# A change to a kernel

A Trainium2 kernel in Tile. Each change is traced through the code before it is run; then its result is given, and at the end why.

## The inputs

From the reference program:

~~~python
kernel_name = 'mk_hybrid_d2_jaxref_r8_4ea434'
~~~

The reference program's inputs, by name, type and shape:

~~~text
L0_attn_a_x: float32 [2, 1024, 128]
L0_attn_a_qkv_w: float32 [384, 128]
L0_attn_a_qkv_b: float32 [384]
L0_attn_a_out_w: float32 [128, 128]
L0_attn_a_out_b: float32 [128]
L0_attn_b_W_in: float32 [256, 128]
L0_attn_b_b_in: float32 [256]
L0_attn_b_W_s: float32 [128, 128]
L0_attn_b_b_s: float32 [128]
L0_attn_b_W_o: float32 [128, 128]
L0_attn_b_b_o: float32 [128]
L0_ffn_w_gate: int32 [384, 128]
L0_ffn_w_up: int32 [384, 128]
L0_ffn_w_down: int32 [128, 384]
L1_attn_a_W_q: float32 [128, 128]
L1_attn_a_W_k: float32 [128, 128]
L1_attn_a_W_v: float32 [128, 128]
L1_attn_a_W_o: float32 [128, 128]
L1_attn_a_W_down_kv: float32 [128, 32]
L1_attn_a_W_up_k: float32 [32, 128]
L1_attn_a_W_up_v: float32 [32, 128]
L1_attn_b_in_proj_w: float32 [560, 128]
L1_attn_b_conv_w: float32 [128, 1, 4]
L1_attn_b_conv_b: float32 [128]
L1_attn_b_out_proj_w: float32 [128, 144]
L1_attn_b_ln_g: float32 [128]
L1_attn_b_ln_b: float32 [128]
L1_attn_b_gn_g: float32 [128]
L1_attn_b_gn_b: float32 [128]
L1_attn_b_A_log: float32 [128, 16]
L1_attn_b_D: float32 [128]
L1_ffn_w1_w: float32 [512, 128]
L1_ffn_w1_s: float32 [512]
L1_ffn_w2_w: float32 [512, 128]
L1_ffn_w2_s: float32 [512]
L1_ffn_h1_w: float32 [512, 512]
L1_ffn_h1_s: float32 [512]
L1_ffn_h2_w: float32 [512, 512]
L1_ffn_h2_s: float32 [512]
L1_ffn_w3_w: float32 [128, 512]
L1_ffn_w3_s: float32 [128]
~~~

## The kernel

This version passes the check below. Parts that the changes do not touch are left out, as marked.

~~~python
import math
from contextlib import ExitStack
import numpy as np
import concourse.bacc as bacc
import concourse.bass as bass
import concourse.tile as tile
from concourse import bass_utils, mybir
from concourse._compat import with_exitstack
from concourse.masks import make_identity
F32 = mybir.dt.float32
I32 = mybir.dt.int32
F32R = mybir.dt.float32r
BF16 = mybir.dt.bfloat16
AF = mybir.ActivationFunctionType
ALU = mybir.AluOpType
AX = mybir.AxisListType
B = 2
S = 1024
D = 128
P = 128
NT = S // P
H = 16
HD = 8
HALF = S // 2
FF0 = 384
FF1 = 512
DL = 32
DS = 16
KW = 4
EPS = 1e-5
QK_EPS = 1e-6
WIN = 8
LOWEST = -3.0e38
LEAD = 12
MAGIC = 0x5F3759DF
NQ, NKEY = 48, 64
BLOCKS = [(q0, min(NQ, HALF - q0), min(max(q0 - WIN, 0), HALF - NKEY)) for q0 in range(0, HALF, NQ)]
OFFSETS = sorted({q0 - k0 for q0, _, k0 in BLOCKS})
C_BIN, C_BS, C_CW, C_CB, C_LNG, C_LNB, C_GNG, C_GNB, C_D, C_ALOG, C_S1, C_S2, C_H1, C_H2 = (
    0, 2, 3, 7, 8, 9, 10, 11, 12, 13, 29, 33, 37, 41)
N_COLS = 45
R_QKVB, R_OUTB, R_BO, R_W3S = 0, 384, 512, 640
N_ROWS = 768
@with_exitstack
def network(ctx: ExitStack, tc: tile.TileContext, i: dict, out: bass.AP):
    nc = tc.nc
    const = ctx.enter_context(tc.tile_pool(name="const", bufs=1))
    work = ctx.enter_context(tc.tile_pool(name="work", bufs=2))
    small = ctx.enter_context(tc.tile_pool(name="small", bufs=2))
    psum = ctx.enter_context(tc.tile_pool(name="psum", bufs=2, space=bass.MemoryType.PSUM))
    serial = [0]
    def name(what):
        serial[0] += 1
        return f"{what}_{serial[0]}"
    def w4(shape, what):
        return work.tile(shape, F32, tag="w4", name=name(what), bufs=12)
    def w16(shape, what):
        return work.tile(shape, F32, tag="w16", name=name(what), bufs=4)
    def sm(shape, what, bufs=1):
        return small.tile(shape, F32, tag=what, name=name(what), bufs=bufs)
    def big(what):
        return psum.tile([P, 2, 512], F32, tag="big", name=name(what))
    def mid(what):
        return psum.tile([P, 512], F32, tag="mid", name=name(what))
    def acc(what):
        return psum.tile([P, 512], F32, tag="acc", name=name(what))
    def flat(t):
        return t.rearrange("p a b -> p (a b)")
    X = []
    for b in range(B):
        xb = const.tile([P, NT, D], F32, name=f"x_{b}")
        for g in range(2):
            nc.sync.dma_start(
                out=xb[:, 4 * g : 4 * g + 4, :],
                in_=i["x"][b, g * 512 : (g + 1) * 512].rearrange("(t p) d -> p t d", p=P),
            )
        X.append(xb)
    def load(key, shape, engine, dtype=F32):
        t = const.tile(shape, dtype, name=key)
        engine.dma_start(out=t, in_=i[key])
        return t
    w0a = load("w0a", [P, 512], nc.scalar)
    rows = const.tile([P, N_ROWS], F32, name="rows")
    nc.scalar.dma_start(out=rows, in_=i["rows"].partition_broadcast(P))
    cols = load("cols", [P, N_COLS], nc.scalar)
    w0i = work.tile([P, 9 * P], I32, tag="w16", name="w0i", bufs=4)
    nc.gpsimd.dma_start(out=w0i, in_=i["w0ffn"])
    w0b = load("w0b", [P, 512], nc.gpsimd)
    w1a = load("w1a", [P, 544], nc.gpsimd)
    w1up = load("w1up", [DL, 256], nc.gpsimd)
    w1f = load("w1ffn", [P, 5632], nc.sync)
    w1b = load("w1b", [P, 688], nc.gpsimd)
    w1bs = load("w1bs", [P, D], nc.gpsimd)
    w1g = load("w1g", [P, 192], nc.gpsimd)
    def col(c, n=1):
        return cols[:, c : c + n]
    ident = const.tile([P, P], F32, name="ident")
    make_identity(nc, ident)
    eps = const.tile([P, 1], F32, name="eps")
    nc.vector.memset(eps, EPS)
    band = const.tile([P, len(OFFSETS), NQ], F32, name="band")
# ... lines 102 to 110 left out
    m44 = const.tile([P, 4, 4], F32, name="m44")
# ... lines 112 to 114 left out
        base=0, channel_multiplier=1,
# ... lines 116 to 118 left out
        base=HD - 1, channel_multiplier=-1,
    )
    mask4 = const.tile([P, 4], F32, name="mask4")
    nc.vector.tensor_reduce(mask4, m44, AX.X, ALU.add)
    spare = {}
    for n in sorted({nq for _, nq, _ in BLOCKS}):
        spare[n] = const.tile([1, 2, NKEY], F32, name=f"spare_{n}")
        nc.vector.memset(spare[n], 0.0)
        nc.vector.memset(spare[n][:, :, n:], 1.0)
    unit = const.tile([1, H * (HD + 1)], F32, name="unit")
    nc.vector.memset(unit, 1.0)
    vds0 = []
    for k in range(3):
        vd = const.tile([P, H, HD + 1], F32, name=f"vd0_{k}")
        nc.vector.memset(vd, 1.0)
        vds0.append(vd)
    def rsqrt(var, n):
# ... lines 136 to 142 left out
        for _ in range(4):
# ... lines 144 to 146 left out
        return y
    def layernorm(x, what):
        st = sm([P, NT, 6], "ln_st")
        mv = sm([P, NT, 2], "ln_mv")
        for t in range(NT):
            nc.vector.bn_stats(st[:, t, :], x[:, t, :])
        for t in range(NT):
            nc.vector.bn_aggr(mv[:, t, :], st[:, t, :])
        rstd = rsqrt(mv[:, :, 1], NT)
        y = w4([P, NT, D], what)
        for t in range(NT):
            nc.vector.tensor_scalar(
                y[:, t, :], x[:, t, :], mv[:, t, 0:1], rstd[:, t : t + 1], ALU.subtract, ALU.mult
            )
        return y
    def transposed(x, write):
        for g in range(2):
            ps = mid("tr")
            for t in range(4):
                nc.tensor.transpose(ps[:, t * P : (t + 1) * P], x[:, 4 * g + t, :], ident)
            write(g, ps)
    def features(x, what):
        t = w4([P, S], what)
        def write(g, ps):
            if g:
                nc.vector.tensor_copy(t[:, 512:], ps)
            else:
                nc.scalar.copy(t[:, :512], ps)
        transposed(x, write)
        return t
    def project(w, x, rows_out=P, more=()):
        ps = big("proj")
        pairs = [(w, x), *more]
        for h in range(2):
            for n, (a, c) in enumerate(pairs):
                nc.tensor.matmul(
                    ps[:rows_out, h, :], a, c[:, h * 512 : (h + 1) * 512],
                    start=n == 0, stop=n == len(pairs) - 1,
                )
        return ps
    def to_tokens(pairs, write):
        for g in range(2):
            ps = mid("tok")
            for t in range(4):
                at = slice((4 * g + t) * P, (4 * g + t + 1) * P)
                for n, (a, w) in enumerate(pairs):
                    nc.tensor.matmul(
                        ps[:, t * P : (t + 1) * P], a[:, at], w,
                        start=n == 0, stop=n == len(pairs) - 1,
                    )
            write(g, ps.rearrange("p (t d) -> p t d", d=D))
    def add_to(x):
        def write(g, ps):
            xs = x[:, 4 * g : 4 * g + 4, :]
            nc.vector.tensor_tensor(xs, xs, ps, ALU.add)
        return write
    def masked(side, dst, ps, j):
        if side:
            nc.scalar.activation(dst, ps, AF.Copy, scale=mask4[:, j : j + 1])
        else:
            nc.vector.tensor_scalar(dst, ps, mask4[:, j : j + 1], None, ALU.mult)
    def row(r, n=NT):
        return rows[:, r : r + D].unsqueeze(1).to_broadcast([P, n, D])
    def dilated(b):
        x = X[b]
        xn = layernorm(x, "xn")
        nc.gpsimd.tensor_tensor(x, x, row(R_OUTB), ALU.add)
        xp = w4([P, 2, HALF], "xp")
        def write(g, ps):
            src = ps.rearrange("p (t r) -> p r t", r=2)
            dst = xp[:, :, g * 256 : (g + 1) * 256]
            if g:
                nc.vector.tensor_copy(dst, src)
            else:
                nc.scalar.copy(dst, src)
        transposed(xn, write)
        qk = [w4([P, 4, 256], "qk") for _ in range(2)]
        n2 = sm([P, 2, 4, 32], "n2")
        for r in range(2):
            for t in range(4):
# ... lines 227 to 265 left out
        oT = w4([P, S], "oT")
        oTr = oT.rearrange("p (t r) -> p r t", r=2)
        def scores(n, q0, nq, k0):
            pv = mid("v")
            for r in range(2):
# ... lines 271 to 298 left out
            return vd, pe
        def values(q0, nq, vd, pe):
            po = acc("av")
            w = HD + 1
            nc.tensor.matmul(
                po[:, : H * w], spare[nq].rearrange("o r q -> o (r q)"), unit,
                start=True, stop=False, skip_group_check=True,
            )
            for h in range(H):
                for r in range(2):
                    nc.tensor.matmul(
                        po[NKEY * r : NKEY * r + nq, h * w : (h + 1) * w],
                        pe[NKEY * r : NKEY * (r + 1), h, :nq], vd[NKEY * r : NKEY * (r + 1), h, :],
                        start=False, stop=True, skip_group_check=True,
                    )
            pn = po[:, : H * w].rearrange("p (h e) -> p h e", e=w)
            rden = sm([P, H], "rden0", 2)
            nc.vector.reciprocal(rden, pn[:, :, HD])
            ot = sm([P, H, HD], "ot", 2)
            nc.vector.tensor_tensor(
                ot, pn[:, :, :HD], rden.unsqueeze(2).to_broadcast([P, H, HD]), ALU.mult
            )
            ps = mid("oT")
            nc.tensor.transpose(ps[:, :P], ot.rearrange("p h e -> p (h e)"), ident)
            nc.scalar.copy(
                oTr[:, :, q0 : q0 + nq], ps[:, :P].rearrange("p (r q) -> p r q", r=2)[:, :, :nq]
            )
        held = None
        for n, (q0, nq, k0) in enumerate(BLOCKS):
            now = (q0, nq, *scores(n, q0, nq, k0))
            if held:
                values(*held)
            held = now
        values(*held)
        to_tokens([(oT, w0a[:, 384:512])], add_to(x))
    w0f = const.tile([P, 9 * P], F32, name="w0f")
    for c in range(3):
        nc.gpsimd.tensor_scalar(
            w0f[:, c * FF0 : (c + 1) * FF0], w0i[:, c * FF0 : (c + 1) * FF0], 1.0 / 127.0, None, ALU.mult
        )
    def ffn0(b):
        x = X[b]
        xT = features(layernorm(x, "xn"), "xT")
        h = w16([P, 3, S], "h")
        for c in range(3):
            pg = project(w0f[:, c * P : (c + 1) * P], xT)
            g = w4([P, S], "g")
            nc.scalar.activation(g, flat(pg), AF.Silu)
            pu = project(w0f[:, FF0 + c * P : FF0 + (c + 1) * P], xT)
            nc.vector.tensor_tensor(h[:, c, :], g, flat(pu), ALU.mult)
        to_tokens(
            [(h[:, c, :], w0f[:, 2 * FF0 + c * P : 2 * FF0 + (c + 1) * P]) for c in range(3)], add_to(x)
        )
    def recurrence(b):
        x = X[b]
        xn = layernorm(x, "xn")
        nc.gpsimd.tensor_tensor(x, x, xn, ALU.add)
        nc.gpsimd.tensor_tensor(x, x, row(R_BO), ALU.add)
        xT = features(xn, "xT")
        pg = project(w0b[:, 0:128], xT)
        g = w4([P, S], "gate")
        nc.scalar.activation(g, flat(pg), AF.Sigmoid, bias=col(C_BIN))
        pv = project(w0b[:, 128:256], xT)
        val = w4([P, S], "val")
        nc.vector.tensor_scalar(val, flat(pv), col(C_BIN + 1), None, ALU.add)
        a = w4([P, S], "a")
        nc.vector.tensor_scalar(a, g, -1.0, 1.0, ALU.mult, ALU.add)
        psv = project(w0b[:, 256:384], val)
        sv = w4([P, S], "sv")
        nc.scalar.activation(sv, flat(psv), AF.Tanh, bias=col(C_BS))
        bb = w4([P, S], "bb")
        nc.vector.tensor_tensor(bb, g, sv, ALU.mult)
        h = w4([P, S], "hs")
        nc.vector.tensor_tensor_scan(h, a, bb, 0.0, ALU.mult, ALU.add)
        to_tokens([(h, w0b[:, 384:512])], add_to(x))
    grow = const.tile([P, 2, S], F32, name="grow")
# ... lines 375 to 380 left out
    NU = 2 * S - P
    fix = const.tile([P, NU], F32, name="fix")
    nc.gpsimd.iota(
        fix, pattern=[[1, NU]], base=-(S - P), channel_multiplier=-1,
        allow_small_or_imprecise_dtypes=True,
    )
    nc.vector.tensor_scalar(fix, fix, 0.0, None, ALU.max)
    nc.scalar.activation(fix, fix, AF.Exp, scale=-0.02)
    wkv = const.tile([P, P], F32, name="wkv")
    nc.gpsimd.tensor_tensor(wkv, w1a[:, 128:256], w1a[:, 256:384], ALU.add)
    W = HD + 1
    vds = []
    for b in range(B):
        vd = const.tile([P, NT, (H - 1) * W + 32], F32, name=f"vd_{b}")
        nc.gpsimd.memset(vd, 1.0)
        vds.append(vd)
    ones = w4([32, S], "ones")
    nc.gpsimd.memset(ones, 1.0)
    dram = ctx.enter_context(tc.tile_pool(name="dram", bufs=1, space=bass.MemoryType.DRAM))
    NK = 34
    split = [
        [dram.tile([H, NK, S], F32, name=f"split_{b}_{k}") for k in range(4)] for b in range(B)
    ]
    for b in range(B):
        for k in (2, 3):
            nc.sync.dma_start(out=split[b][k][:, 32:34, :], in_=ones)
    def full_attention():
        def prepare(b):
            x = X[b]
            xT = features(layernorm(x, "xn"), "xT")
            def parts(ps, side, form, scale):
                t = w4([P, S], "scaled")
                nc.vector.scalar_tensor_tensor(
                    t, flat(ps), scale, grow[:, form ^ side ^ 1, :], ALU.mult, ALU.mult
                )
                hi = w4([P, S], "hi")
                nc.scalar.copy(hi.bitcast(F32R), t)
                lo = w4([P, S], "lo")
                nc.gpsimd.tensor_tensor(lo.bitcast(F32R), t, hi, ALU.subtract)
                dst = split[b][2 * side + form]
                for k, part in enumerate((hi, lo, hi, lo) if side else (hi, hi, lo, lo)):
                    nc.sync.dma_start(out=dst[:, 8 * k : 8 * k + 8, :], in_=part)
            pq = project(w1a[:, 0:128], xT)
            parts(pq, 0, 0, 1.0 / math.sqrt(D))
            pkv = project(wkv, xT)
            kv = w4([P, S], "kv")
            nc.vector.tensor_copy(kv, flat(pkv))
            pl = project(w1a[:, 512:544], kv, rows_out=DL)
            lat = w4([DL, S], "lat")
            nc.scalar.copy(lat, flat(pl[:DL]))
            pk = project(w1up[:, 0:128], lat)
            parts(pk, 1, 0, 1.0)
            parts(pq, 0, 1, 1.0 / math.sqrt(D))
            parts(pk, 1, 1, 1.0)
            def write(n, ps):
                v = vds[b][:, 4 * n : 4 * n + 4, : H * W].rearrange("p t (h e) -> p t h e", e=W)
                nc.vector.tensor_copy(v[:, :, :, :HD], ps.rearrange("p t (h e) -> p t h e", e=HD))
            to_tokens([(lat, w1up[:, 128:256])], write)
        held = {}
        def fetch(b, pair):
            t = w16([P, 2, 2, S], "qk")
            for form in range(2):
                for side in range(2):
                    n = NK if side else 32
                    for c in range(2):
                        nc.sync.dma_start(
                            out=t[64 * c : 64 * c + n, form, side, :],
                            in_=split[b][2 * side + form][2 * pair + c, :n],
                        )
            held[b, pair] = t, sm([P, 2, 2, NT], "m2", 3)
        def rows_of(t, form, side, c, n, at, cols):
            return t[64 * c : 64 * c + n, form, side, at : at + cols].bitcast(F32R)
        def maxima(b, pair, c, t, half):
            qk, m2 = held[b, pair]
            ps = mid("sc")
            nc.tensor.matmul(
                ps, rows_of(qk, 0, 0, c, 32, t * P, P), rows_of(qk, 0, 1, c, 32, half * 512, 512),
                start=True, stop=True,
            )
            junk = work.tile([P, 512], BF16, tag="junk", name=name("junk"), bufs=2)
            at = S - P - t * P + half * 512
            nc.vector.tensor_tensor_reduce(
                out=junk, in0=ps, in1=fix[:, at : at + 512], scale=1.0, scalar=LOWEST,
                op0=ALU.mult, op1=ALU.max, accum_out=m2[:, half, c, t : t + 1],
            )
        def shift(b, pair):
            qk, m2 = held[b, pair]
            m = sm([P, 2 * NT], "m", 2)
            nc.vector.tensor_tensor(
                m, m2[:, 0].rearrange("p c t -> p (c t)"), m2[:, 1].rearrange("p c t -> p (c t)"),
                ALU.max,
            )
            ps = mid("mT")
            nc.tensor.transpose(ps[: 2 * NT, :P], m, ident)
            hl = sm([2 * NT, 2, P], "mhl", 2)
            nc.scalar.activation(hl[:, 0, :].bitcast(F32R), ps[: 2 * NT, :P], AF.Copy, scale=-1.0)
            nc.vector.scalar_tensor_tensor(
                hl[:, 1, :].bitcast(F32R), ps[: 2 * NT, :P], -1.0, hl[:, 0, :],
                ALU.mult, ALU.subtract,
            )
            for form in (1, 0):
                for c in range(2):
                    for part in range(2):
                        r = 64 * c + 32 + part
                        nc.sync.dma_start(
                            out=qk[r : r + 1, form, 0, :].rearrange("o (t n) -> o t n", n=P),
                            in_=hl[NT * c : NT * c + NT, part, :],
                        )
        def weights(b, pair, kb, c, half):
            qk, _ = held[b, pair]
            sc = flat(big("sc"))
            q0 = half * 512
            d = min(max(kb * P - q0, 0), 512)
            cuts = [(1, 0, d, 0), (0, d, 512 - d, d)]
            diagonal = q0 <= kb * P < q0 + 512
            if diagonal:
                cuts.append((1, d, P, 512))
            for form, at, n, to in cuts:
                if n:
                    nc.tensor.matmul(
                        sc[:, to : to + n], rows_of(qk, form, 1, c, NK, kb * P, P),
                        rows_of(qk, form, 0, c, NK, q0 + at, n), start=True, stop=True,
                    )
            n = 512 + P * diagonal
            pe = w4([P, S], "pe")
            nc.scalar.activation(pe[:, :n], sc[:, :n], AF.Exp)
            if diagonal:
                here, there = pe[:, d : d + P], pe[:, 512 : 512 + P]
                nc.gpsimd.affine_select(
                    out=here, in_=here, pattern=[[1, P]], compare_op=ALU.is_ge, fill=0.0,
                    base=0, channel_multiplier=-1,
                )
                nc.gpsimd.affine_select(
                    out=there, in_=there, pattern=[[-1, P]], compare_op=ALU.is_ge, fill=0.0,
                    base=-1, channel_multiplier=1,
                )
                nc.gpsimd.tensor_tensor(here, here, there, ALU.add)
            return pe
        sums, outs = {}, {}
        def values(b, pair, kb, pes):
            if kb == 0:
                sums[b, pair] = acc("o")
            po = sums[b, pair]
            for k, pe in enumerate(pes):
                at = (2 * pair + k // 2) * W
                nc.tensor.matmul(
                    po[32 * k : 32 * k + 32, :], vds[b][:, kb, at : at + 32], pe[:, :512],
                    start=kb == 0, stop=kb == NT - 1,
                )
            if kb == NT - 1:
                finish(b, pair)
        def finish(b, pair):
            po = sums.pop((b, pair))
            if pair == 0:
                outs[b] = w4([P, NT, D], "att")
            o = outs[b]
            ev = w4([P, 512], "ev")
            nc.scalar.copy(ev, po)
            ps = mid("oT")
            for t in range(4):
                nc.tensor.transpose(ps[:, t * P : (t + 1) * P], ev[:, t * P : (t + 1) * P], ident)
            pt = ps.rearrange("p (t k e) -> p t k e", t=4, k=4)
            rden = sm([P, 4, 4], "rden", 2)
            nc.vector.reciprocal(rden, pt[:, :, :, HD])
            for half in range(2):
                dst = o[:, 4 * half : 4 * half + 4, 16 * pair : 16 * pair + 16]
                nc.vector.tensor_tensor(
                    dst.rearrange("p t (c e) -> p t c e", e=HD), pt[:, :, half::2, :HD],
                    rden[:, :, half::2].unsqueeze(3).to_broadcast([P, 4, 2, HD]), ALU.mult,
                )
            if pair == 7:
                for half in range(2):
                    ps = mid("oTT")
                    for t in range(4):
                        nc.tensor.transpose(
                            ps[:, t * P : (t + 1) * P], o[:, 4 * half + t, :], ident
                        )
                    oT = w4([P, 512], "oT")
                    nc.scalar.copy(oT, ps)
                    ps = mid("tok")
                    for t in range(4):
                        nc.tensor.matmul(
                            ps[:, t * P : (t + 1) * P], oT[:, t * P : (t + 1) * P],
                            w1a[:, 384:512], start=True, stop=True,
                        )
                    add_to(X[b])(half, ps.rearrange("p (t d) -> p t d", d=D))
        pairs = [(b, pair) for b in range(B) for pair in range(8)]
        units = [
            (at, c, t, half)
            for at in pairs for c in range(2) for t in range(NT) for half in range(2)
        ]
        def ahead(n):
            for _ in range(n):
                if not units:
                    return
                at, *u = units.pop(0)
                if at not in held:
                    if at[1] == 0 and at[0]:
                        prepare(at[0])
                    fetch(*at)
                maxima(*at, *u)
                if not units or units[0][0] != at:
                    shift(*at)
        prepare(0)
        ahead(32 + LEAD)
        late = None
        for at in pairs:
            for kb in range(NT):
                pes = []
                for k in range(4):
                    ahead(1)
                    pes.append(weights(*at, kb, k // 2, k % 2))
                if late:
                    values(*late)
                late = (*at, kb, pes)
        values(*late)
    w3 = w1f[:, 5120:].rearrange("p (k d) -> p k d", d=D)
    nc.gpsimd.tensor_tensor(w3, w3, row(R_W3S, 4), ALU.mult)
    def ffn1(b):
        x = X[b]
        xT = features(layernorm(x, "xn"), "xT")
        h0 = w16([P, 4, S], "h0")
        for c in range(4):
            p1 = project(w1f[:, c * P : (c + 1) * P], xT)
            t = w4([P, S], "silu")
            nc.scalar.activation(t, flat(p1), AF.Silu, scale=col(C_S1 + c))
            p2 = project(w1f[:, FF1 + c * P : FF1 + (c + 1) * P], xT)
            nc.vector.scalar_tensor_tensor(
                h0[:, c, :], flat(p2), col(C_S2 + c), t, ALU.mult, ALU.mult
            )
        for base, scale in ((1024, C_H1), (3072, C_H2)):
            h1 = w16([P, 4, S], "h1")
            for c in range(4):
                pairs = [
                    (w1f[:, base + k * FF1 + c * P : base + k * FF1 + (c + 1) * P], h0[:, k, :])
                    for k in range(4)
                ]
                ps = project(*pairs[0], more=pairs[1:])
                nc.scalar.activation(h1[:, c, :], flat(ps), AF.Gelu, scale=col(scale + c))
            h0 = h1
        to_tokens(
            [(h0[:, k, :], w1f[:, 5120 + k * P : 5120 + (k + 1) * P]) for k in range(4)], add_to(x)
        )
    A = const.tile([P, DS], F32, name="A")
    nc.scalar.activation(A, col(C_ALOG, DS), AF.Exp)
    nc.vector.tensor_scalar(A, A, -1.0, None, ALU.mult)
    gmean = const.tile([P, 8, 16], F32, name="gmean")
# ... lines 628 to 630 left out
        base=0, channel_multiplier=1,
# ... lines 632 to 634 left out
        base=15, channel_multiplier=-1,
    )
    gm = gmean.rearrange("p a b -> p (a b)")
    cmean = const.tile([P, 4, 32], F32, name="cmean")
# ... lines 639 to 641 left out
    pick2 = const.tile([2 * 32, 2, 32], F32, name="pick2")
    nc.vector.memset(pick2, 1.0)
    nc.gpsimd.affine_select(
        out=pick2, in_=pick2, pattern=[[32, 2], [1, 32]], compare_op=ALU.is_equal, fill=0.0,
        base=0, channel_multiplier=-1,
    )
    pick = const.tile([2 * 32, 32], F32R, name="pick")
    nc.vector.tensor_tensor(pick, pick2[:, 0, :], pick2[:, 1, :], ALU.add)
    def state_space(b):
        x = X[b]
        u = layernorm(x, "xn")
        nc.gpsimd.tensor_tensor(x, x, u, ALU.add)
        hn = layernorm(u, "hn")
        hT = w4([P, S], "hT")
        def write(g, ps):
            nc.vector.tensor_scalar(
                hT[:, g * 512 : (g + 1) * 512], ps, col(C_LNG), col(C_LNB), ALU.mult, ALU.add
            )
        transposed(hn, write)
        px = project(w1b[:, 0:128], hT)
        xs = w16([P, KW - 1 + S], "xs")
        nc.gpsimd.memset(xs[:, : KW - 1], 0.0)
        nc.vector.tensor_copy(xs[:, KW - 1 :], flat(px))
        pz = project(w1b[:, 128:256], hT)
        zs = w4([P, S], "zs")
# ... lines 667 to 687 left out
        nc.scalar.activation(e, e, AF.Exp, scale=-1.0)
# ... lines 689 to 697 left out
        def row_of(n):
            ps = big("row")
            for half in range(2):
                nc.tensor.matmul(
                    ps[:, half, :], pick[:, n : n + 1].to_broadcast([4 * DS, P]),
                    bc[:, half * 512 : (half + 1) * 512].bitcast(F32R), start=True, stop=True,
                )
            return flat(ps)
# ... lines 706 to 731 left out
        for half in range(2):
# ... lines 733 to 736 left out
        for half in range(2):
# ... lines 738 to 747 left out
        nc.vector.tensor_tensor(gv, gv, mv[:, 1:2], ALU.add)
        pv = mid("gv")
        nc.tensor.matmul(pv[:, 0:1], gm, gv, start=True, stop=True)
        gr = rsqrt(pv[:, 0:1], 1)
        nc.vector.tensor_tensor(gr, gr, col(C_GNG), ALU.mult)
        nc.vector.tensor_scalar(y, y, gmu, gr, ALU.subtract, ALU.mult)
        nc.vector.scalar_tensor_tensor(y, y, col(C_GNB), zs, ALU.add, ALU.mult)
        to_tokens([(y, w1b[:, 560:688]), (ss, w1bs), (hT, w1b[:, 384:512])], add_to(x))
    def store(b):
        for g in range(2):
            nc.sync.dma_start(
                out=out[b, g * 512 : (g + 1) * 512].rearrange("(t p) d -> p t d", p=P),
                in_=X[b][:, 4 * g : 4 * g + 4, :],
            )
    for stage in (dilated, ffn0, recurrence, ffn0):
        for b in range(B):
            stage(b)
    full_attention()
    ffn1(0)
    state_space(0)
    ffn1(1)
    state_space(1)
    ffn1(0)
    ffn1(1)
    for b in range(B):
        store(b)
def _stacked(w):
    n, m = w.shape[0] // P, w.shape[1]
    return w.reshape(n, P, m).transpose(1, 0, 2).reshape(P, n * m)
def _columns(v):
    return v.reshape(-1, P).T
def _grouped(w):
    out = np.zeros((w.shape[0], 4, 32), w.dtype)
    out[:, :, :4] = w.reshape(-1, 4, 4).transpose(0, 2, 1)
    return out.reshape(-1, P)
def kernel(**v):
    v = {k: np.asarray(a) for k, a in v.items()}
# ... lines 785 to 816 left out
    ins = {
        k: nc.dram_tensor(f"in_{k}", a.shape, mybir.dt.from_np(a.dtype), kind="ExternalInput").ap()
        for k, a in given.items()
    }
    out = nc.dram_tensor("out", (B, S, D), F32, kind="ExternalOutput").ap()
    with tile.TileContext(nc) as tc:
        network(tc, ins, out)
    r = bass_utils.run_bass_kernel_spmd(nc, [{f"in_{k}": a for k, a in given.items()}], core_ids=[0])
    return r.results[0]["out"]
~~~

## The check

Each version is built for the chip and then run in the instruction-level simulator with its race detector on. The run must end, and the outputs must be finite and agree with the reference within bounds. A version can fail by a data race, a semaphore race, a deadlock, NaN or inf, wrong values, a read of memory that it has not written, or a refusal by the build. The simulator fills memory that was never written with NaN and refuses most reads of bytes that still belong to an earlier tile. Tile gives a tile its slot at its first write; tiles of one tag take their slots in the order in which the code first writes them, while other ready work may be reordered; a deadlock over slots is found when the kernel is built.

## Change 1, to the kernel above

~~~diff
--- before.py
+++ after.py
@@ -32,6 +32,8 @@
 WIN = 8
 LOWEST = -3.0e38
 LEAD = 12
+ORDER = "m0m1d2m3mtv"
+NSC, NS1 = 3, 3
 MAGIC = 0x5F3759DF
 NQ, NKEY = 48, 64
 BLOCKS = [(q0, min(NQ, HALF - q0), min(max(q0 - WIN, 0), HALF - NKEY)) for q0 in range(0, HALF, NQ)]
@@ -45,25 +47,29 @@
 def network(ctx: ExitStack, tc: tile.TileContext, i: dict, out: bass.AP):
     nc = tc.nc
     const = ctx.enter_context(tc.tile_pool(name="const", bufs=1))
-    work = ctx.enter_context(tc.tile_pool(name="work", bufs=2))
+    work = [None]
     small = ctx.enter_context(tc.tile_pool(name="small", bufs=2))
-    psum = ctx.enter_context(tc.tile_pool(name="psum", bufs=2, space=bass.MemoryType.PSUM))
+    psum = [None]
+    large = [None]
+    count = [0]
+    NMID = [2]
     serial = [0]
+    label = ['']
     def name(what):
         serial[0] += 1
-        return f"{what}_{serial[0]}"
+        return f"{label[0]}_{what}_{serial[0]}"
     def w4(shape, what):
-        return work.tile(shape, F32, tag="w4", name=name(what), bufs=12)
+        return work[0].tile(shape, F32, tag="w4", name=name(what), bufs=count[0])
     def w16(shape, what):
-        return work.tile(shape, F32, tag="w16", name=name(what), bufs=4)
+        return large[0].tile(shape, F32, tag="w16", name=name(what), bufs=4)
     def sm(shape, what, bufs=1):
         return small.tile(shape, F32, tag=what, name=name(what), bufs=bufs)
     def big(what):
-        return psum.tile([P, 2, 512], F32, tag="big", name=name(what))
+        return psum[0].tile([P, 2, 512], F32, tag="big", name=name(what))
     def mid(what):
-        return psum.tile([P, 512], F32, tag="mid", name=name(what))
+        return psum[0].tile([P, 512], F32, tag="mid", name=name(what), bufs=NMID[0])
     def acc(what):
-        return psum.tile([P, 512], F32, tag="acc", name=name(what))
+        return psum[0].tile([P, 512], F32, tag="acc", name=name(what))
     def flat(t):
         return t.rearrange("p a b -> p (a b)")
     X = []
@@ -83,8 +89,6 @@
     rows = const.tile([P, N_ROWS], F32, name="rows")
     nc.scalar.dma_start(out=rows, in_=i["rows"].partition_broadcast(P))
     cols = load("cols", [P, N_COLS], nc.scalar)
-    w0i = work.tile([P, 9 * P], I32, tag="w16", name="w0i", bufs=4)
-    nc.gpsimd.dma_start(out=w0i, in_=i["w0ffn"])
     w0b = load("w0b", [P, 512], nc.gpsimd)
     w1a = load("w1a", [P, 544], nc.gpsimd)
     w1up = load("w1up", [DL, 256], nc.gpsimd)
@@ -208,6 +212,7 @@
     def row(r, n=NT):
         return rows[:, r : r + D].unsqueeze(1).to_broadcast([P, n, D])
     def dilated(b):
+        label[0] = f'dilated{b}'
         x = X[b]
         xn = layernorm(x, "xn")
         nc.gpsimd.tensor_tensor(x, x, row(R_OUTB), ALU.add)
@@ -332,24 +337,27 @@
         values(*held)
         to_tokens([(oT, w0a[:, 384:512])], add_to(x))
     w0f = const.tile([P, 9 * P], F32, name="w0f")
-    for c in range(3):
-        nc.gpsimd.tensor_scalar(
-            w0f[:, c * FF0 : (c + 1) * FF0], w0i[:, c * FF0 : (c + 1) * FF0], 1.0 / 127.0, None, ALU.mult
-        )
+    def load_early():
+        for c in range(3):
+            at = slice(c * FF0, (c + 1) * FF0)
+            t = work[0].tile([P, FF0], I32, tag="w4", name=f"w0i_{c}", bufs=count[0])
+            nc.gpsimd.dma_start(out=t, in_=i["w0ffn"][:, at])
+            nc.gpsimd.tensor_scalar(w0f[:, at], t, 1.0 / 127.0, None, ALU.mult)
     def ffn0(b):
+        label[0] = f'ffn0{b}'
         x = X[b]
         xT = features(layernorm(x, "xn"), "xT")
-        h = w16([P, 3, S], "h")
+        h = []
         for c in range(3):
             pg = project(w0f[:, c * P : (c + 1) * P], xT)
             g = w4([P, S], "g")
             nc.scalar.activation(g, flat(pg), AF.Silu)
             pu = project(w0f[:, FF0 + c * P : FF0 + (c + 1) * P], xT)
-            nc.vector.tensor_tensor(h[:, c, :], g, flat(pu), ALU.mult)
-        to_tokens(
-            [(h[:, c, :], w0f[:, 2 * FF0 + c * P : 2 * FF0 + (c + 1) * P]) for c in range(3)], add_to(x)
-        )
+            h.append(w4([P, S], "h"))
+            nc.vector.tensor_tensor(h[c], g, flat(pu), ALU.mult)
+        to_tokens([(h[c], w0f[:, 2 * FF0 + c * P : 2 * FF0 + (c + 1) * P]) for c in range(3)], add_to(x))
     def recurrence(b):
+        label[0] = f'recurrence{b}'
         x = X[b]
         xn = layernorm(x, "xn")
         nc.gpsimd.tensor_tensor(x, x, xn, ALU.add)
@@ -394,17 +402,12 @@
         vd = const.tile([P, NT, (H - 1) * W + 32], F32, name=f"vd_{b}")
         nc.gpsimd.memset(vd, 1.0)
         vds.append(vd)
-    ones = w4([32, S], "ones")
-    nc.gpsimd.memset(ones, 1.0)
     dram = ctx.enter_context(tc.tile_pool(name="dram", bufs=1, space=bass.MemoryType.DRAM))
-    NK = 34
     split = [
-        [dram.tile([H, NK, S], F32, name=f"split_{b}_{k}") for k in range(4)] for b in range(B)
+        [dram.tile([H, 32, S], F32, name=f"split_{b}_{k}") for k in range(4)] for b in range(B)
     ]
-    for b in range(B):
-        for k in (2, 3):
-            nc.sync.dma_start(out=split[b][k][:, 32:34, :], in_=ones)
-    def full_attention():
+    def full_attention(heads):
+        label[0] = 'attention'
         def prepare(b):
             x = X[b]
             xT = features(layernorm(x, "xn"), "xT")
@@ -436,97 +439,127 @@
                 v = vds[b][:, 4 * n : 4 * n + 4, : H * W].rearrange("p t (h e) -> p t h e", e=W)
                 nc.vector.tensor_copy(v[:, :, :, :HD], ps.rearrange("p t (h e) -> p t h e", e=HD))
             to_tokens([(lat, w1up[:, 128:256])], write)
+        keys = [[heads.tile([P, S], F32, name=f"keys_{f}_{n}") for n in range(3 - f)] for f in range(2)]
+        queries = [
+            [[heads.tile([P, S], F32, name=f"queries_{f}_{n}_{c}") for c in range(2)] for n in range(3 - f)]
+            for f in range(2)
+        ]
+        one = [const.tile([P, 1], F32, name=f"ones_{c}") for c in range(1)][0]
+        nc.gpsimd.memset(one, 1.0)
+        for r in (62, 126):
+            nc.gpsimd.affine_select(
+                out=one, in_=one, pattern=[[0, 1]], compare_op=ALU.not_equal, fill=2.0, base=-r,
+                channel_multiplier=1,
+            )
+            nc.gpsimd.affine_select(
+                out=one, in_=one, pattern=[[0, 1]], compare_op=ALU.not_equal, fill=2.0, base=-r - 1,
+                channel_multiplier=1,
+            )
+        nc.vector.tensor_scalar(one, one, -1.0, None, ALU.add)
+        for f in range(2):
+            for t in keys[f]:
+                nc.vector.tensor_copy(t.bitcast(F32R), one.to_broadcast([P, S]))
+            for qs in queries[f]:
+                for t in qs:
+                    nc.gpsimd.memset(t.bitcast(F32R), 0.0)
         held = {}
-        def fetch(b, pair):
-            t = w16([P, 2, 2, S], "qk")
-            for form in range(2):
-                for side in range(2):
-                    n = NK if side else 32
-                    for c in range(2):
-                        nc.sync.dma_start(
-                            out=t[64 * c : 64 * c + n, form, side, :],
-                            in_=split[b][2 * side + form][2 * pair + c, :n],
-                        )
-            held[b, pair] = t, sm([P, 2, 2, NT], "m2", 3)
-        def rows_of(t, form, side, c, n, at, cols):
-            return t[64 * c : 64 * c + n, form, side, at : at + cols].bitcast(F32R)
-        def maxima(b, pair, c, t, half):
-            qk, m2 = held[b, pair]
-            ps = mid("sc")
-            nc.tensor.matmul(
-                ps, rows_of(qk, 0, 0, c, 32, t * P, P), rows_of(qk, 0, 1, c, 32, half * 512, 512),
-                start=True, stop=True,
-            )
-            junk = work.tile([P, 512], BF16, tag="junk", name=name("junk"), bufs=2)
+        def fetch(b, pair, f):
+            n = (8 * b + pair) % (3 - f)
+            k, q = keys[f][n], queries[f][n]
+            for c in range(2):
+                r = slice(64 * c, 64 * c + 32)
+                nc.sync.dma_start(out=q[c][r], in_=split[b][f][2 * pair + c])
+                nc.sync.dma_start(out=k[r], in_=split[b][2 + f][2 * pair + c])
+            held[b, pair][0].append((k, q))
+        def maxima(b, pair, c, t, half, pin):
+            at, m2 = held[b, pair]
+            k, q = at[0]
+            r = slice(64 * c, 64 * c + 64)
+            ps = psum[0].tile([P, 512], F32, tag="mid", name=name("s1"), bufs=NMID[0])
+            pin(nc.tensor.matmul(
+                ps, q[c][r, t * P : (t + 1) * P].bitcast(F32R),
+                k[r, half * 512 : (half + 1) * 512].bitcast(F32R), start=True, stop=True,
+            ))
+            junk = work[0].tile([P, 512], BF16, tag="junk", name=name("junk"), bufs=2)
             at = S - P - t * P + half * 512
             nc.vector.tensor_tensor_reduce(
                 out=junk, in0=ps, in1=fix[:, at : at + 512], scale=1.0, scalar=LOWEST,
                 op0=ALU.mult, op1=ALU.max, accum_out=m2[:, half, c, t : t + 1],
             )
-        def shift(b, pair):
-            qk, m2 = held[b, pair]
+        def shift(b, pair, pin):
+            at, m2 = held[b, pair]
             m = sm([P, 2 * NT], "m", 2)
             nc.vector.tensor_tensor(
                 m, m2[:, 0].rearrange("p c t -> p (c t)"), m2[:, 1].rearrange("p c t -> p (c t)"),
                 ALU.max,
             )
             ps = mid("mT")
-            nc.tensor.transpose(ps[: 2 * NT, :P], m, ident)
+            pin(nc.tensor.transpose(ps[: 2 * NT, :P], m, ident))
             hl = sm([2 * NT, 2, P], "mhl", 2)
             nc.scalar.activation(hl[:, 0, :].bitcast(F32R), ps[: 2 * NT, :P], AF.Copy, scale=-1.0)
             nc.vector.scalar_tensor_tensor(
                 hl[:, 1, :].bitcast(F32R), ps[: 2 * NT, :P], -1.0, hl[:, 0, :],
                 ALU.mult, ALU.subtract,
             )
-            for form in (1, 0):
+            for f in (1, 0):
                 for c in range(2):
-                    for part in range(2):
-                        r = 64 * c + 32 + part
+                    for k in range(2):
+                        r = 64 * (1 - c) + 62 + k
                         nc.sync.dma_start(
-                            out=qk[r : r + 1, form, 0, :].rearrange("o (t n) -> o t n", n=P),
-                            in_=hl[NT * c : NT * c + NT, part, :],
+                            out=at[f][1][c][r : r + 1].rearrange("o (t n) -> o t n", n=P),
+                            in_=hl[NT * c : NT * c + NT, k],
                         )
-        def weights(b, pair, kb, c, half):
-            qk, _ = held[b, pair]
-            sc = flat(big("sc"))
+        def pinned(ins):
+            tc.keep_in_program_order(ins)
+        def weights(b, pair, kb, k, pe):
+            at, _ = held[b, pair]
+            c, half = k // 2, k % 2
+            sc = psum[0].tile([P, 512], F32, tag="sc", name=name("sc"), bufs=NSC)
             q0 = half * 512
             d = min(max(kb * P - q0, 0), 512)
-            cuts = [(1, 0, d, 0), (0, d, 512 - d, d)]
-            diagonal = q0 <= kb * P < q0 + 512
-            if diagonal:
-                cuts.append((1, d, P, 512))
-            for form, at, n, to in cuts:
+            for f, start, n in ((1, 0, d), (0, d, 512 - d)):
                 if n:
-                    nc.tensor.matmul(
-                        sc[:, to : to + n], rows_of(qk, form, 1, c, NK, kb * P, P),
-                        rows_of(qk, form, 0, c, NK, q0 + at, n), start=True, stop=True,
-                    )
-            n = 512 + P * diagonal
-            pe = w4([P, S], "pe")
-            nc.scalar.activation(pe[:, :n], sc[:, :n], AF.Exp)
-            if diagonal:
-                here, there = pe[:, d : d + P], pe[:, 512 : 512 + P]
-                nc.gpsimd.affine_select(
-                    out=here, in_=here, pattern=[[1, P]], compare_op=ALU.is_ge, fill=0.0,
-                    base=0, channel_multiplier=-1,
-                )
-                nc.gpsimd.affine_select(
-                    out=there, in_=there, pattern=[[-1, P]], compare_op=ALU.is_ge, fill=0.0,
-                    base=-1, channel_multiplier=1,
-                )
-                nc.gpsimd.tensor_tensor(here, here, there, ALU.add)
-            return pe
-        sums, outs = {}, {}
-        def values(b, pair, kb, pes):
+                    keys_, queries_ = at[f]
+                    pinned(nc.tensor.matmul(
+                        sc[:, start : start + n], keys_[:, kb * P : (kb + 1) * P].bitcast(F32R),
+                        queries_[c][:, q0 + start : q0 + start + n].bitcast(F32R),
+                        start=True, stop=True,
+                    ))
+            nc.scalar.activation(pe[:, k, :], sc, AF.Exp)
+        def diagonal(b, pair, kb, pe):
+            at, _ = held[b, pair]
+            keys_, queries_ = at[1]
+            r = slice(kb * P, (kb + 1) * P)
+            sc = psum[0].tile([P, 512], F32, tag="aux", name=name("dg"), bufs=1)
+            for c in range(2):
+                pinned(nc.tensor.matmul(
+                    sc[:, c * P : (c + 1) * P], keys_[:, r].bitcast(F32R),
+                    queries_[c][:, r].bitcast(F32R), start=True, stop=True,
+                ))
+            pd = work[0].tile([P, 2, P], F32, tag="pd", name=name("pd"), bufs=3)
+            nc.scalar.activation(pd.rearrange("p c q -> p (c q)"), sc[:, : 2 * P], AF.Exp)
+            d = kb % 4 * P
+            here = pe.rearrange("p (c h) q -> p c h q", c=2)[:, :, kb // 4, d : d + P]
+            nc.gpsimd.affine_select(
+                out=pd, in_=pd, pattern=[[0, 2], [-1, P]], compare_op=ALU.is_ge, fill=0.0,
+                base=-1, channel_multiplier=1,
+            )
+            nc.gpsimd.affine_select(
+                out=here, in_=here, pattern=[[0, 2], [1, P]], compare_op=ALU.is_ge, fill=0.0,
+                base=0, channel_multiplier=-1,
+            )
+            nc.gpsimd.tensor_tensor(here, here, pd, ALU.add)
+        sums, outs, tails = {}, {}, []
+        def values(b, pair, kb, pe):
             if kb == 0:
-                sums[b, pair] = acc("o")
+                sums[b, pair] = psum[0].tile([P, 512], F32, tag="o", name=name("o"), bufs=1)
             po = sums[b, pair]
-            for k, pe in enumerate(pes):
+            for k in range(4):
                 at = (2 * pair + k // 2) * W
-                nc.tensor.matmul(
-                    po[32 * k : 32 * k + 32, :], vds[b][:, kb, at : at + 32], pe[:, :512],
+                pinned(nc.tensor.matmul(
+                    po[32 * k : 32 * k + 32, :], vds[b][:, kb, at : at + 32], pe[:, k, :],
                     start=kb == 0, stop=kb == NT - 1,
-                )
+                ))
             if kb == NT - 1:
                 finish(b, pair)
         def finish(b, pair):
@@ -536,67 +569,96 @@
             o = outs[b]
             ev = w4([P, 512], "ev")
             nc.scalar.copy(ev, po)
-            ps = mid("oT")
-            for t in range(4):
-                nc.tensor.transpose(ps[:, t * P : (t + 1) * P], ev[:, t * P : (t + 1) * P], ident)
-            pt = ps.rearrange("p (t k e) -> p t k e", t=4, k=4)
-            rden = sm([P, 4, 4], "rden", 2)
-            nc.vector.reciprocal(rden, pt[:, :, :, HD])
+            def aux(what):
+                return psum[0].tile([P, 512], F32, tag="aux", name=name(what), bufs=1)
+            def divide():
+                ps = aux("oT")
+                for t in range(4):
+                    r = slice(t * P, (t + 1) * P)
+                    pinned(nc.tensor.transpose(ps[:, r], ev[:, r], ident))
+                pt = ps.rearrange("p (t k e) -> p t k e", t=4, k=4)
+                rden = sm([P, 4, 4], "rden", 2)
+                nc.vector.reciprocal(rden, pt[:, :, :, HD])
+                for half in range(2):
+                    dst = o[:, 4 * half : 4 * half + 4, 16 * pair : 16 * pair + 16]
+                    nc.vector.tensor_tensor(
+                        dst.rearrange("p t (c e) -> p t c e", e=HD), pt[:, :, half::2, :HD],
+                        rden[:, :, half::2].unsqueeze(3).to_broadcast([P, 4, 2, HD]), ALU.mult,
+                    )
+            tails.append(divide)
+            if pair < 7:
+                return
             for half in range(2):
-                dst = o[:, 4 * half : 4 * half + 4, 16 * pair : 16 * pair + 16]
-                nc.vector.tensor_tensor(
-                    dst.rearrange("p t (c e) -> p t c e", e=HD), pt[:, :, half::2, :HD],
-                    rden[:, :, half::2].unsqueeze(3).to_broadcast([P, 4, 2, HD]), ALU.mult,
-                )
-            if pair == 7:
-                for half in range(2):
-                    ps = mid("oTT")
+                oT = w4([P, 512], "oT")
+                def turn(half=half, oT=oT):
+                    ps = aux("oTT")
                     for t in range(4):
-                        nc.tensor.transpose(
+                        pinned(nc.tensor.transpose(
                             ps[:, t * P : (t + 1) * P], o[:, 4 * half + t, :], ident
-                        )
-                    oT = w4([P, 512], "oT")
+                        ))
                     nc.scalar.copy(oT, ps)
-                    ps = mid("tok")
+                def outwards(half=half, oT=oT):
+                    ps = aux("tok")
                     for t in range(4):
-                        nc.tensor.matmul(
-                            ps[:, t * P : (t + 1) * P], oT[:, t * P : (t + 1) * P],
-                            w1a[:, 384:512], start=True, stop=True,
-                        )
+                        r = slice(t * P, (t + 1) * P)
+                        pinned(nc.tensor.matmul(
+                            ps[:, r], oT[:, r], w1a[:, 384:512], start=True, stop=True
+                        ))
                     add_to(X[b])(half, ps.rearrange("p (t d) -> p t d", d=D))
+                tails.extend([turn, outwards])
         pairs = [(b, pair) for b in range(B) for pair in range(8)]
         units = [
             (at, c, t, half)
             for at in pairs for c in range(2) for t in range(NT) for half in range(2)
         ]
-        def ahead(n):
+        def ahead(n, pin=pinned):
             for _ in range(n):
                 if not units:
                     return
                 at, *u = units.pop(0)
                 if at not in held:
-                    if at[1] == 0 and at[0]:
-                        prepare(at[0])
-                    fetch(*at)
-                maxima(*at, *u)
+                    held[at] = [], sm([P, 2, 2, NT], "m2", 3)
+                    fetch(*at, 0)
+                maxima(*at, *u, pin)
                 if not units or units[0][0] != at:
-                    shift(*at)
+                    shift(*at, pin)
         prepare(0)
-        ahead(32 + LEAD)
+        held[0, 0] = [], sm([P, 2, 2, NT], "m2", 3)
+        for f in range(2):
+            fetch(0, 0, f)
+        ahead(32 + LEAD, lambda ins: None)
+        label[0] = 'prep1'
+        prepare(1)
+        label[0] = 'attention'
+        yield
         late = None
-        for at in pairs:
+        for n, at in enumerate(pairs):
             for kb in range(NT):
-                pes = []
-                for k in range(4):
-                    ahead(1)
-                    pes.append(weights(*at, kb, k // 2, k % 2))
-                if late:
-                    values(*late)
-                late = (*at, kb, pes)
+                if kb == 0 and n + 1 < len(pairs):
+                    fetch(*pairs[n + 1], 1)
+                pe = work[0].tile([P, 4, 512], F32, tag="pe", name=name("pe"), bufs=3)
+                h = kb // 4
+                for op in ORDER:
+                    if op == "m":
+                        ahead(1)
+                    elif op == "d":
+                        diagonal(*at, kb, pe)
+                    elif op == "t":
+                        if tails:
+                            tails.pop(0)()
+                    elif op == "v":
+                        if late:
+                            values(*late)
+                    else:
+                        weights(*at, kb, (h, 2 + h, 1 - h, 3 - h)[int(op)], pe)
+                late = (*at, kb, pe)
         values(*late)
+        for step in tails:
+            step()
     w3 = w1f[:, 5120:].rearrange("p (k d) -> p k d", d=D)
     nc.gpsimd.tensor_tensor(w3, w3, row(R_W3S, 4), ALU.mult)
     def ffn1(b):
+        label[0] = f'ffn1{b}'
         x = X[b]
         xT = features(layernorm(x, "xn"), "xT")
         h0 = w16([P, 4, S], "h0")
@@ -648,6 +710,7 @@
     pick = const.tile([2 * 32, 32], F32R, name="pick")
     nc.vector.tensor_tensor(pick, pick2[:, 0, :], pick2[:, 1, :], ALU.add)
     def state_space(b):
+        label[0] = f'state_space{b}'
         x = X[b]
         u = layernorm(x, "xn")
         nc.gpsimd.tensor_tensor(x, x, u, ALU.add)
@@ -759,16 +822,39 @@
                 out=out[b, g * 512 : (g + 1) * 512].rearrange("(t p) d -> p t d", p=P),
                 in_=X[b][:, 4 * g : 4 * g + 4, :],
             )
-    for stage in (dilated, ffn0, recurrence, ffn0):
-        for b in range(B):
-            stage(b)
-    full_attention()
-    ffn1(0)
-    state_space(0)
-    ffn1(1)
-    state_space(1)
-    ffn1(0)
-    ffn1(1)
+    def phase(which, n, side="left"):
+        count[0] = n
+        work[0] = scope.enter_context(tc.tile_pool(name=f"work_{which}", bufs=2, side=side, reuse_waits="tile"))
+        psum[0] = scope.enter_context(
+            tc.tile_pool(name=f"psum_{which}", bufs=2, space=bass.MemoryType.PSUM, reuse_waits="tile")
+        )
+    heads = tc.tile_pool(name="heads", bufs=1, side="right", reuse_waits="tile")
+    with ExitStack() as scope:
+        phase("early", 12)
+        load_early()
+        with tc.tile_pool(name="large_early", bufs=1, side="right", reuse_waits="tile") as large[0]:
+            for b in range(B):
+                dilated(b)
+        for stage in (ffn0, recurrence, ffn0):
+            for b in range(B):
+                stage(b)
+        attention = full_attention(heads.__enter__())
+        next(attention)
+    with ExitStack() as scope:
+        phase("attention", 7)
+        NMID[0] = NS1
+        list(attention)
+    heads.__exit__(None, None, None)
+    with ExitStack() as scope:
+        phase("late", 13)
+        NMID[0] = 2
+        with tc.tile_pool(name="large_late", bufs=1, side="right", reuse_waits="tile") as large[0]:
+            ffn1(0)
+            state_space(0)
+            ffn1(1)
+            state_space(1)
+            ffn1(0)
+            ffn1(1)
     for b in range(B):
         store(b)
 def _stacked(w):
@@ -819,7 +905,7 @@
         for k, a in given.items()
     }
     out = nc.dram_tensor("out", (B, S, D), F32, kind="ExternalOutput").ap()
-    with tile.TileContext(nc) as tc:
+    with tile.TileContext(nc, schedule_with_timeline_sim=True) as tc:
         network(tc, ins, out)
     r = bass_utils.run_bass_kernel_spmd(nc, [{f"in_{k}": a for k, a in given.items()}], core_ids=[0])
     return r.results[0]["out"]
~~~

### Trace

1. Hunks in order.
 - Constants `ORDER`, `NSC`, `NS1`. The helpers now reach pools through `work[0]`, `large[0]`, `psum[0]`, with counts `count[0]` and `NMID[0]`.
 - `w0i` moves from one w16 tile to three w4 tiles in `load_early`.
 - `ffn0` takes three w4 tiles in place of one w16 tile.
 - `ones` and rows 32:34 of `split` go away.
 - Attention becomes a generator. It gets fixed `keys` (5 tiles) and `queries` (10 tiles) in `heads`, and new PSUM tags `sc`, `aux`, `o`.
 - It also gets work tags `pe` and `pd`, a deferred `tails` list, and PE order pinning.
 - Phases early, attention and late open their own pools; scheduling uses a timeline option.

2. PSUM banks.
 - Early: `big` 2×2, `mid` 2, `acc` 2, which is 8.
 - Attention: `mid` with `NMID[0] = NS1` 3, `sc` 3, `aux` 1, `o` 1, which is 8. Does anything in that phase still call `big` or `acc`? `prepare(0)` and `prepare(1)` both run before `yield`, and after it only `mid("mT")` and direct tiles appear. Closed at 8.
 - Late: `NMID[0] = 2` again, at most 8.

3. SBUF bytes per partition.
 - Const: X 8192, w0a 2048, rows 3072, cols 192, w0b 2048, w1a 2176, w1up 1024, w1f 22528, w1b 2752, w1bs 512, w1g 768, ident 512, eps 32. Running sum 45856.
 - Then band 576 (offsets 0, 8, 32), m44 64, mask4 32, spare 1024, unit 576, vd0 1728, w0f 4608, grow 8192, fix 7680, wkv 512, vds 2·8·167·4 = 10688. Sum 81536. A, gmean, cmean, pick2, pick and `one` add about 1504, giving 83040.
 - Small, visible tags: 192+64+1024+128+1024+384+128+2048+128 = 5120, giving 88160.
 - Attention phase: heads 15·4096 = 61440, w4 7·4096 = 28672, junk 2048, pd 3072, pe 3·8192 = 24576, sum 119808. The total is 207968 against about 208 KiB, the usable figure the Trainium skill gives for SBUF. The spare is about 4,900 for unseen small tags in `rsqrt`, `dilated` and `state_space`.
 - Late phase: 13·4096 + 4·16384 = 118784, lower.
 - Early with heads: 49152+2048+61440 = 112640, and `large_early` is closed before `heads.__enter__()`.
 The printed sums fit.

4. Contents of keys and queries. `one` starts at 1. The selects set rows 62, 63, 126, 127 to 2.0, and adding -1.0 leaves 1 there and 0 elsewhere. `keys` copies that over all 1024 columns; `queries` is zeroed. `fetch` overwrites rows 64c..64c+31 of q[c] and of k. Every row of a K=128 matmul is therefore written and finite.

5. Does q[c] pick up the wrong head or shift? For c=0, the shift goes to r = 64·(1-0)+62+k, rows 126 and 127; for c=1, rows 62 and 63. The matching key rows hold 1. The other head's key rows meet zeros in q[c], and other rows are zero. The product is head c plus shift high plus shift low, as the old 34 rows gave.

6. Can a stale shift enter `maxima`? It reads rows 64c..64c+63. For c=0 those are rows 0..63, and q[0] has its shift at 126, 127, so q[0][62:64] is 0. For c=1, rows 64..127, shift at 62, 63. A reused buffer still adds nothing.

7. Loop counts. `ORDER` holds four `m`, so 32 units per pair.
 - Early: `ahead(44)` does pair 0's 32 units, then `shift`, which needs `at[0]` and `at[1]`; both were fetched by hand. Then 12 units of pair 1 with `fetch(*at, 0)`.
 - Pair 0, kb=0: `fetch(pairs[1], 1)` appends form 1. The 20 remaining units finish at kb=4, and `shift` finds both forms. At kb=5 pair 2 enters `held` with form 0.
 - Pair 1, kb=0: form 1 for pair 2 appended after form 0. The list order is right throughout.
 - Last: at pair 15, `n + 1 < len(pairs)` is false and units are exhausted midway; `ahead` returns.

8. Buffer reuse. Form 0 has 3 sets: pair 3 takes set 0 at pair 1's kb=5, after pair 0's last weights. Form 1 has 2 sets: pair 2 takes set 0 at pair 1's kb=0, again after pair 0's weights. The writes follow the reads in the code, so Tile's tracked dependencies cover them without a cycle. Batch 1 uses (8+pair), continuing the rotation; its `split` tiles are written by `prepare(1)` before the yield.

9. Weights. d and the forms match the old cuts. For kb=5, half=1: d=128, form 1 covers 0..127 and form 0 covers 128..511. Both use `start=True` in one bank. The second clears bits, and the Trainium skill says `first_mm` clears bits and not data, so the first block stays readable. `diagonal` writes two disjoint 128-column blocks, again without accumulation.

10. Diagonal view. `pe` index k = 2c+h and `"p (c h) q -> p c h q"` agree. The order tuple (h, 2+h, 1-h, 3-h) places both diagonal halves before `d`. At kb=5, h=1: k=1 and 3 are written first, and `here` is columns 128..255 of those. The masks keep q ≥ k in `here` and k > q in `pd`, as before. GpSimd touches only SBUF.

11. Slots and pinned PE order. `o` has one buffer: pair p's last values run at kb=0 of pair p+1 and copy to `ev`; the next `o` write is at kb=1. `aux`: `dg` at `d` is consumed by Exp and `oT` at `t` by VectorE, with no later PE instruction needed to free either. `pe` has 3, of which two are live. w4 has 7: `att`, `ev` and two `oT`, plus the next `ev` and `att`, in first-write order; at most six. Does `outwards` wait on something queued behind it? The order is divide, turn, outwards, one per kb, and batch 0's five tails drain at kb 1..5 of pair 8. At the end `for step in tails` runs the rest. No cycle.

12. Closures. `divide` binds per-call `o`, `ev`, `pair`; `turn` and `outwards` bind `half` and `oT` by default. `maxima` reuses the name `at` only after k and q are taken. `scope` is set before `phase` is called.

13. Phase crossings. What lives past early? `held` holds heads tiles and small `m2`; junk, `s1` and prepare's tiles are finished in code. `w0f` is written by `load_early` before `ffn0`; its three w4 slots free on the GpSimd multiply. `ffn0` needs xT, g and three h at once, within 12.

14. Operand legality. `t.bitcast(F32R)` is a `gpsimd.memset` target and a `tensor_copy` target. The element is 4 bytes and the values 0 and 1 are exact. The Trainium skill does not say whether such a memset is refused. The matmul operands of `weights` and `diagonal` are 128×128 by at most 512 columns. `maxima` uses 64 rows from partition 0 or 64, for both operands, into its own bank.

15. Unseen lines in `dilated`, `scores`, `rsqrt`, `state_space` and `kernel` cannot be checked for a direct `work.tile`. The keywords `side` and `reuse_waits` and the call `tc.keep_in_program_order` are builder behaviour.

16. Weighing. No printed line yields a certain fault. The riskiest new access is the full-K matmul over reused `queries` with shift rows in the opposite half, closed by `r = 64 * (1 - c) + 62 + k` together with the zeroed rows. The remaining risk is a build refusal, from the thin space or the F32R memset. The forecast is a pass.

Verdict before the run: it passes the check (chance of passing: 77 in 100).

### Result

The version was refused by the build.

~~~text
AssertionError: memset: ap has dtype dt.float32r, which MEMSET cannot write (the compiler back end fails NEFF generation with NCC_IXCG864, an ISA check); memset a float32 bitcast of the access pattern instead, ap.bitcast(dt.float32), which fills it with the constant's float32 bits (a float32r matmul truncates the low 12 mantissa bits of whatever the tile holds)
  line 909, in kernel: network(tc, ins, out)
  line 842, in network: next(attention)
  line 464, in full_attention: nc.gpsimd.memset(t.bitcast(F32R), 0.0)
~~~

## Trying a fix

The build refuses a MEMSET whose target has dtype float32r. The message names line 464, `nc.gpsimd.memset(t.bitcast(F32R), 0.0)`, reached from `next(attention)` at line 842. Step 14 raised that memset as a question and left it open; step 16 weighed it as a risk of refusal. Change 1 added the line to zero the ten `queries` tiles, which are declared F32, so the bitcast alone makes the target float32r. A repair can keep every row zeroed and give MEMSET a float32 target: dropping the bitcast does both, and the bits of 0.0 need no rounding. The matmuls bitcast `queries` themselves. The printed `tensor_copy` into `keys` also writes F32R, but it is no MEMSET; the other printed memsets have float32 targets.

~~~diff
--- before.py
+++ after.py
@@ -462,5 +462,5 @@
             for qs in queries[f]:
                 for t in qs:
-                    nc.gpsimd.memset(t.bitcast(F32R), 0.0)
+                    nc.gpsimd.memset(t, 0.0)
         held = {}
         def fetch(b, pair, f):
~~~

The target becomes float32, as the message asks, and the zeros have the same bits when a matmul reads them as F32R. No tile, slot or count changes. The refusal came before any unit of attention was built, so it may hide a later fault: the space of the attention phase, 207968 of about 212,800 bytes before unseen small tags, or the pinned order on the tensor engine. The counts printed in the trace hold, so a pass is likelier. Chance of passing: 77 in 100.

The patched version passed the check.

The patched version builds and passes, so the refusal is gone and the attention phase fits; it was not run on a chip. The patch cures the fault: MEMSET now has a float32 target and fills `queries` with the same zero bits. It gives up nothing of the change. The forecast's "The counts printed in the trace hold" is false for step 7: the units run out at `kb` 4 of pair index 14, not during pair 15.

## Why change 1 failed

The rule that decides the case comes from the message: MEMSET cannot write float32r. It belongs to the instruction, since `nc.vector.tensor_copy(t.bitcast(F32R), one.to_broadcast([P, S]))` is built a few lines earlier and stays in the patched version. Before the change every printed memset, that of `ones` among them, had a plain `F32` target.

On a chip. The build refuses this version, so no program exists and nothing reaches a chip.

The trace in hindsight. Step 14 left the deciding question open. It picked out the `gpsimd.memset` on `t.bitcast(F32R)` and noted "The element is 4 bytes and the values 0 and 1 are exact." Neither point bears on whether MEMSET accepts the dtype. Step 16 went wrong: "No printed line yields a certain fault" is false, since the build refuses this memset whatever the left-out lines hold. It kept the memset as a remaining risk but called the full-K matmul the riskiest new access, so the real line was seen and underweighted.

Step 7 also misplaced the end of the units: 468 of the 512 remain after `ahead(32 + LEAD)`, and at four per `kb` they run out at `kb` 4 of the pair with index 14. This slip does no harm.

The printed code held a hint, though not the rule. Before the change, float32r targets were written by copies, activations, `tensor_tensor` and `scalar_tensor_tensor`, as in `hi.bitcast(F32R)` and `pick`. The changed line was the first printed memset with such a target.

The bank total of 8 and the space sum of 207968 bytes hold for the printed tiles, and the patched version's build shows that the unseen small tags fit as well.

To carry over. When a change gives an instruction a float32r output, by a bitcast or by the tile's own dtype, check that this very instruction may write that dtype: `tensor_copy` passed here and MEMSET was refused. For a constant such as 0.0, look for a fill through a plain float32 view.
